# A change to a kernel

A Trainium2 kernel in raw Bass. Each change is traced through the code before it is run; then its result is given, and at the end why.

## The inputs

From the reference program:

~~~python
kernel_name = 'mk_conv_attn_hybrid_d4_conv_nchw96_c62a26'
~~~

The reference program's inputs, by name, type and shape:

~~~text
x: float32 [4, 96, 64, 64]
L0_conv_ln_g: float32 [2, 96]
L0_conv_ln_b: float32 [2, 96]
L0_conv_in_w: float32 [2, 96, 384]
L0_conv_conv_w: float32 [2, 192, 4]
L0_conv_conv_b: float32 [2, 192]
L0_conv_xproj_w: float32 [2, 192, 38]
L0_conv_dt_w: float32 [2, 6, 192]
L0_conv_dt_b: float32 [2, 192]
L0_conv_A_log: float32 [2, 192, 16]
L0_conv_Dp: float32 [2, 192]
L0_conv_out_w: float32 [2, 192, 96]
L0_conv_gp_w: float32 [96, 96]
L0_conv_gp_b: float32 [96]
L0_conv_fus_w: float32 [96, 192]
L0_conv_fus_b: float32 [96]
L0_conv_bn_g: float32 [96]
L0_conv_bn_b: float32 [96]
L1_conv_w3: float32 [96, 1, 3, 3]
L1_conv_b3: float32 [96]
L1_conv_w5: float32 [96, 1, 5, 5]
L1_conv_b5: float32 [96]
L1_conv_w7: float32 [96, 1, 7, 7]
L1_conv_b7: float32 [96]
L1_conv_wf: float32 [96, 288, 1, 1]
L1_conv_bf: float32 [96]
L2_attn_Wqkv: float32 [96, 288]
L2_attn_bqkv: float32 [288]
L2_attn_Wff: float32 [96, 96]
L2_attn_bff: float32 [96]
L2_ffn_W1: float32 [384, 96]
L2_ffn_b1: float32 [384]
L2_ffn_W2: float32 [96, 384]
L2_ffn_b2: float32 [96]
L3_attn_Wqkv: float32 [96, 288]
L3_attn_bqkv: float32 [288]
L3_attn_Wff: float32 [96, 96]
L3_attn_bff: float32 [96]
L3_ffn_W1: float32 [384, 96]
L3_ffn_b1: float32 [384]
L3_ffn_W2: float32 [96, 384]
L3_ffn_b2: float32 [96]
~~~

## The kernel

This version passes the check below. Parts that the changes do not touch are left out, as marked.

~~~python
import numpy as np
import concourse.bass as bass
from concourse import mybir
from contextlib import ExitStack
FP32 = mybir.dt.float32
FP16 = mybir.dt.float16
BF16 = mybir.dt.bfloat16
FP8 = mybir.dt.float8e5
ALU = mybir.AluOpType
ACT = mybir.ActivationFunctionType
AXIS = mybir.AxisListType
BATCH, C, SIDE = 4, 96, 64
TOKENS = SIDE * SIDE
DIN, STATES, TAPS, RANK = 2 * C, 16, 4, 6
CHUNK = 512
CHUNKS = TOKENS // CHUNK
GROUPS = 3
HALF = 64
STEP_UNITS = STATES * GROUPS
H_RING, P_RING, RING = 8, 8, 5
SAVED_AT_ONCE = 4
B_BANKS, Y_BANKS = 4, 2
SUM_LAG = 5
B_LEAD, DECAY_LEAD = 3, 4
POOL_UNITS, POOL_LEAD, B_RING = (19, 23, 27, 31, 35, 47), 4, 2
# ... lines 26 to 32 left out
C_FROM, DT_ROW = DT_AT + 2 * RANK, 2 * BC_ROWS
EPS = 1e-5
LN_EXP_SET = "natural_log_exp_and_others"
ORDER = []
# ... lines 37 to 66 left out
def due(slots, at):
    return [i for i, slot in enumerate(slots) if slot == at]
MEAN, VAR, OUT, X_FIRST, G2, Z_FIRST, PROJ, STEP, STEP2 = range(9)
def bank_uses():
    table, count = {}, [0, 0]
    for w in range(-1, STEPS + 1):
        norm, rest = [MEAN, VAR], [X_FIRST, G2, Z_FIRST, PROJ, STEP, STEP2]
# ... lines 74 to 97 left out
def b_landings(load):
    return sum(2 if POOL_UNITS[i % POOLED] >= 2 * STATES else 1 for i in range(load % B_RING, load + 1, B_RING))
# ... lines 100 to 107 stand in the diff
            @block.sync
            def _(sp):
                for tile, src in pairs:
                    sp.dma_start(tile, src).then_inc(loaded, 16)
                for tile, src, landed in ahead:
                    sp.dma_start(tile, src).then_inc(landed, 16)
                sp.wait_ge(loaded, 16 * len(pairs))
        nc.sync.sem_clear(loaded)
# ... lines 116 to 123 stand in the diff
        identity = sb("identity", [128, 128])
        mean_w = sb("mean_w", [C, C])
# ... lines 126 to 133 left out
        cols = sb("cols", [128, 2, GROUPS, 3])
# ... lines 135 to 164 left out
        prod = sb("prod", [128, P_RING, CHUNK])
        carry = sb("carry", [128, 4, STEP_UNITS])
        bpsum = ctx.enter_context(nc.psum_tensor("bpsum", [128, B_BANKS, CHUNK], FP32))
        ypsum = ctx.enter_context(nc.psum_tensor("ypsum", [128, Y_BANKS, CHUNK], FP32))
        mm = ctx.enter_context(nc.psum_tensor("mm", [128, 2, CHUNK], FP32))
# ... lines 170 to 178 left out
        (x0_loaded, x1_loaded, c0_loaded, c1_loaded, c2_loaded, c3_loaded, b0_loaded, b1_loaded, rows_ready, rows_stored, b_moved,
# ... lines 180 to 184 left out
         bands_clear, bands_set, bands_stored, bands_spread) = sems
        c_loaded = (c0_loaded, c1_loaded, c2_loaded, c3_loaded)
        b_loaded = (b0_loaded, b1_loaded)
        bank_full, bank_read = (bank0_full, bank1_full), (bank0_read, bank1_read)
        x_loaded, f_stored = (x0_loaded, x1_loaded), (f0_stored, f1_stored)
# ... lines 190 to 196 stand in the diff
            (w_x_raw[:, :, :], dram["w_x"]), (w_z[:, :, :], dram["w_z"]),
            (w_proj[:, :, :, 0:BC_ROWS], dram["w_proj"][:, :, :, 0:BC_ROWS]),
            (w_proj[:, :, :, BC_ROWS:DT_ROW], dram["w_proj"][:, :, :, C_FROM:C_FROM + BC_ROWS]),
            (w_proj[:, :, :, DT_ROW:], dram["w_proj"][:, :, :, DT_AT:DT_AT + 2 * RANK]),
            (w_dt[DT_ROW:DT_ROW + 2 * RANK, :, :, :], dram["w_dt"]),
# ... lines 202 to 205 left out
        with nc.semaphore("a_exp") as a_exp, nc.semaphore("picked") as picked, nc.semaphore("w_turned") as w_turned, \
                nc.semaphore("turned_copied") as turned_copied, nc.semaphore("w_folded") as w_folded:
            turned = decay[0:C, 0, 0:2 * 128].rearrange("p (k n) -> p k n", k=2)
            with nc.Block() as block:
# ... lines 210 to 232 left out
                def _(pe):
                    for part in range(2):
                        last = pe.transpose(mm[0:C, 0, 128 * part:128 * part + 128], w_out[:, 1, part, :], identity[:, :])
                    last.then_inc(w_turned, 1)
                    pe.wait_ge(turned_copied, 1)
                    for part in range(2):
                        last = pe.matmul(mm[:, 1, C * part:C * part + C], turned[:, part, :], w_fus[:, :], start=True, stop=True)
                    last.then_inc(w_folded, 1)
                @block.scalar
                def _(act):
                    act.activation(decay_rate[:, :, :, :], decay_rate[:, :, :, :], ACT.Exp).then_inc(a_exp, 1)
                    act.wait_ge(w_turned, 1)
# ... lines 245 to 256 stand in the diff
            nc.sync.sem_clear(picked)
# ... lines 258 to 264 left out
        def broadcast_rows(queue, kind, k, g, first, count, tile, loaded):
            for r0, r1, b in (((0, 128, 0),), ((0, 128, 1),), ((0, HALF, 0), (HALF, 128, 1)))[g]:
                rows = bc_dram[k % 2, kind, b, first:first + count, :].rearrange("s n -> (s n)")
                queue.dma_start(tile[r0:r1], rows.unsqueeze(0).to_broadcast([r1 - r0, count * CHUNK])).then_inc(loaded, 16)
# ... lines 269 to 274 left out
        with nc.Block() as block:
            @block.sync
            def _(sp):
                def load_x(pair, c):
                    sp.dma_start(x_in[pair][:, :, :],
                                 dram["x"][:, 2 * pair:2 * pair + 2, c * CHUNK:c * CHUNK + CHUNK]).then_inc(x_loaded[pair], 16)
# ... lines 281 to 297 left out
                def finish(w):
# ... lines 299 to 301 left out
                    if layer == 1:
                        sp.dma_start(f_dram[:, 2 * pair:2 * pair + 2, (c + 1) * CHUNK:(c + 2) * CHUNK],
# ... lines 304 to 314 stand in the diff
                    load_c(i)
                for w in range(STEPS):
                    for at in range(C_LOADS):
# ... lines 318 to 322 left out
                        if i < STEPS * C_LOADS:
# ... lines 324 to 334 stand in the diff
            def _(pe):
# ... lines 336 to 720 left out
        nc.all_engine_barrier(sem_only=True)
# ... lines 722 to 729 stand in the diff
SQUARE_AFTER, ROOT_AFTER = (5, 3), 5
CENTER_AFTER, VARIANCE_AFTER, SCALE_AFTER = 1, 4, 6
TILE = 128
TILES = TOKENS // TILE
HEADS = 6
HEAD = C // HEADS
HIDDEN = 4 * C
# ... lines 737 to 749 stand in the diff
        wk = sb("wk", [C + 1, 2, C])
        wv = sb("wv", [C + 1, 2, C])
        wff = sb("wff", [C, 2, C])
        bff = sb("bff", [C + 1, 2, C])
        head_mask = sb("head_mask", [C, C])
        w1 = sb("w1", [C, 2, HIDDEN], FP8)
        w2 = sb("w2", [128, 2, THIRDS, C], FP8)
        b1 = sb("b1", [128, 2, THIRDS])
        b2 = sb("b2", [128, 2, 4, C])
# ... lines 759 to 764 stand in the diff
            group_mean = tmp("group_mean", [C, C])
            eps = tmp("eps2", [128, 1])
            scale0 = tmp("scale0", [C, 1])
            shift0 = tmp("shift0", [C, BATCH])
            gp_wt = tmp("gp_wt", [C, C])
            fus2 = tmp("fus2", [C, C])
            gpt = tmp("gpt", [C, 40])
# ... lines 772 to 812 stand in the diff
            const = gpt[:, 20:24]
            shifted = gpt[:, 24:28]
# ... lines 815 to 863 stand in the diff
                        pe.wait_ge(mean_ready, b + 1)
                        pe.matmul(tp[0:C, 0, 480 + b:481 + b], group_mean[:, :], small[:, b, 0:1],
                                  start=True, stop=True).then_inc(pre_mm, 1)
# ... lines 867 to 911 stand in the diff
                                   saturate=False)
                    act.activation(b8[:, 2 * THIRDS:].rearrange("p (l j n) -> p l j n", l=2, j=4), b2[:, :, :, :], ACT.Copy,
                                   saturate=False).then_inc(dev_cast, 1)
# ... lines 915 to 933 stand in the diff
                    def chain(ins):
                        count[0] += 1
# ... lines 936 to 948 stand in the diff
                            return small[:, b, i:i + 1]
                        dve.wait_ge(pre_mm, 2 * b + 1)
                        dve.wait_ge(mean_ready, b + 1)
                        chain(dve.tensor_copy(at(2), mean))
# ... lines 953 to 958 stand in the diff
                        chain(dve.reciprocal(at(6), at(5)))
                        chain(dve.tensor_tensor(at(7), at(2), at(6), ALU.mult))
                        dve.tensor_scalar(at(7), at(7), -1.0, None, ALU.mult).then_inc(gn_ready, 1)
                    for b in range(BATCH):
                        dve.bn_aggr(x_mean[:, b, :], x_stats[:, b, 0:CHUNKS, :].rearrange("p c k -> p (c k)"))
                        last = dve.bn_aggr(f_mean[:, b, :], f_stats[:, b, 1:, :].rearrange("p c k -> p (c k)"))
# ... lines 965 to 970 stand in the diff
                    chain(dve.tensor_tensor(shifted, f_mean[:, :, 0], const, ALU.add))
                    chain(dve.tensor_reduce(mu, shifted, AXIS.X, ALU.add))
                    chain(dve.tensor_scalar(mu, mu, 1.0 / BATCH, None, ALU.mult))
                    chain(dve.tensor_scalar(shifted, shifted, mu, None, ALU.subtract))
                    chain(dve.tensor_tensor(shifted, shifted, shifted, ALU.mult))
                    chain(dve.tensor_tensor(shifted, shifted, f_mean[:, :, 1], ALU.add))
                    chain(dve.tensor_reduce(var, shifted, AXIS.X, ALU.add))
                    dve.tensor_scalar(var, var, 1.0 / BATCH, EPS, ALU.mult, ALU.add).then_inc(var_ready, 1)
                    dve.wait_ge(root_ready, 1)
# ... lines 980 to 1004 stand in the diff
        dev = sb("dev_t", [128, TILES, C])
        haug = sb("haug", [128, 2, TILES, C + 1])
        h_t = sb("h_t", [C + 1, TOKENS])
        h8 = sb("h8", [C, TOKENS], FP8)
# ... lines 1009 to 1013 left out
        out_rows = sb("out_rows", [C, 2, CHUNK])
# ... lines 1015 to 1018 left out
        handles = [ctx.enter_context(nc.semaphore(n)) for n in names]
# ... lines 1020 to 1022 left out
        group_loaded = (group0_loaded, group1_loaded, group2_loaded, group3_loaded)
        out_stored = (out0_stored, out1_stored)
# ... lines 1025 to 1037 left out
        for p in range(PHASES + 1):
# ... lines 1039 to 1050 left out
                fills[MLP_O, p, CHUNKS - 1] = len(fills)
            else:
# ... lines 1053 to 1058 stand in the diff
                def load_group(i):
# ... lines 1060 to 1076 stand in the diff
            def _(pe):
                def fuse(i):
                    if i >= 2:
# ... lines 1080 to 1088 stand in the diff
                    pe.wait_ge(x1_ready, i + 1)
                    for k in range(GROUP_TOKENS // TILE):
                        half, j = divmod(k, 4)
                        last = pe.transpose(convp[:, i % 2, half, j * C:j * C + C], x1[:, i % 2, k * TILE:(k + 1) * TILE],
                                            ident[0:C, 0:C])
                    last.then_inc(rows_full, 1)
                def turn(p, c, kind, rows):
# ... lines 1096 to 1098 left out
                    for j in range(4):
                        last = pe.transpose(tp[0:rows, fill % 2, j * TILE:(j + 1) * TILE], haug[:, p % 2, 4 * c + j, 0:rows],
# ... lines 1101 to 1274 left out
            def _(dve):
                count = [0]
                def chain(ins):
                    count[0] += 1
                    ins.then_inc(dve_step, 1)
                    dve.wait_ge(dve_step, count[0])
# ... lines 1281 to 1293 left out
                def variance(v):
                    dve.wait_ge(ln_squared, v + 1)
                    chain(dve.tensor_reduce(stat[:, 1, :], haug[:, v % 2, :, 0:C], AXIS.X, ALU.add))
                    dve.tensor_scalar(stat[:, 1, :], stat[:, 1, :], 1.0 / C, LN_EPS, ALU.mult, ALU.add).then_inc(ln_var, 1)
                def scale(v):
                    dve.wait_ge(ln_root, v + 1)
                    chain(dve.reciprocal(stat[:, 2, :], stat[:, 2, :]))
                    dve.tensor_tensor(haug[:, v % 2, :, 0:C], dev[:, :, :], stat[:, 2, :].unsqueeze(2).to_broadcast([128, TILES, C]),
                                      ALU.mult).then_inc(ln_ready, 1)
                def add_input(i):
                    dve.wait_ge(conv_full, i + 1)
# ... lines 1305 to 1312 stand in the diff
                        center(p + 1)
                    for i in due(FUSE_PHASE, p):
                        add_input(2 * CONV_GROUPS + i)
# ... lines 1316 to 1318 left out
                    dve.tensor_copy(gram[:, 0, :], mp[0:C + 1, 0, 0:C + 1]).then_inc(gram_step, 1)
                    dve.wait_ge(small_mm, 4 * n + 1)
                    dve.tensor_copy(gram[:, 1, 0:C], mp[0:C + 1, 1, 0:C]).then_inc(gram_step, 1)
                    dve.wait_ge(small_mm, 4 * n + 2)
                    dve.tensor_tensor(gram[0:C, 2, 0:C], mp[0:C, 0, 0:C], head_mask[:, :], ALU.mult).then_inc(gram_step, 1)
# ... lines 1324 to 1329 left out
                    src = residual_of(p)
# ... lines 1331 to 1410 left out
        for g, parts in enumerate(spans):
# ... lines 1412 to 1430 left out
    for g, parts in enumerate(spans):
# ... lines 1432 to 1456 left out
def hybrid_kernel(nc, dram, out):
    f_dram = nc.dram_tensor("fused_map", (C, BATCH, CHUNK + TOKENS), FP32, kind="Internal").ap()
    x0_dram = nc.dram_tensor("x0_biased_map", (C, BATCH, TOKENS), FP32, kind="Internal").ap()
    with nc.sbuf_tensor("x_stats", [C, BATCH, CHUNKS + 1, 6], FP32) as x_stats, \
            nc.sbuf_tensor("f_stats", [C, BATCH, CHUNKS + 1, 6], FP32) as f_stats:
# ... lines 1462 to 1468 left out
    dram = {k[3:]: nc.dram_tensor(k, a.shape, mybir.dt.from_np(a.dtype), kind="ExternalInput").ap()
            for k, a in arrays.items()}
# ... lines 1471 to 1474 left out
~~~

## The check

Each version is built for the chip and then run in the instruction-level simulator with its race detector on. The run must end, and the outputs must be finite and agree with the reference within bounds. A version can fail by a data race, a semaphore race, a deadlock, NaN or inf, wrong values, a read of memory that it has not written, or a refusal by the build. The simulator fills memory that was never written with NaN and refuses most reads of bytes that still belong to an earlier tile.

## Change 1, to the kernel above

~~~diff
--- before.py
+++ after.py
@@ -100,8 +100,12 @@
 def c_landings(load):
     return sum(2 if i % C_LOADS >= 2 * C_LOADS // GROUPS else 1 for i in range(load % C_RING, load + 1, C_RING))
 SIDES = (3, 5, 7)
-TAP_AT, TAPS_ALL = (0, 3, 8), 15
-SPREAD_AT = (9, 13)
+ROW_BLOCKS, BLOCK_ROWS, EDGE = 4, 16, 3
+PATCH_ROWS, HALF_SIDE = BLOCK_ROWS + 2 * EDGE, SIDE // 2
+HALF_ROW = HALF_SIDE + EDGE
+PATCH, PATCH_OUT = 4 * PATCH_ROWS, 2 * BLOCK_ROWS * len(SIDES)
+TAP_ROWS, TAP_COLS = PATCH_ROWS + BLOCK_ROWS - 1, 9
+SPREAD_AT = 9
 def load_all(nc, pairs, ahead):
     with nc.semaphore("setup_loaded") as loaded:
         with nc.Block() as block:
@@ -116,8 +120,8 @@
         nc.all_engine_barrier(sem_only=True)
 def mamba_phase(nc, dram, f_dram, x_stats, f_stats):
     bc_dram = nc.dram_tensor("bc_map", (2, 2, 2, STATES, CHUNK), FP32, kind="Internal").ap()
-    tap_dram = nc.dram_tensor("tap_bands", (C, 2 * SIDE, TAPS_ALL), FP32, kind="Internal").ap()
-    dram["band_rows"] = nc.dram_tensor("band_rows", (C, SIDE, SIDE, TAPS_ALL), FP32, kind="Internal").ap()
+    tap_dram = nc.dram_tensor("tap_map", (C, TAP_COLS, TAP_ROWS * len(SIDES)), FP32, kind="Internal").ap()
+    dram["patch_rows"] = nc.dram_tensor("patch_rows", (PATCH, C, 2, PATCH_OUT), FP32, kind="Internal").ap()
     with ExitStack() as ctx:
         def sb(name, shape, dtype=FP32):
             return ctx.enter_context(nc.sbuf_tensor(name, shape, dtype))
@@ -190,7 +194,8 @@
         spare = states[0:C, :, :].rearrange("p r n -> p (r n)")
         conv_rows = spare[:, 0:2 * TAPS * DIN].rearrange("p (l k n) -> p l k n", l=2, k=TAPS)
         w_x_raw = spare[:, 2 * TAPS * DIN:2 * TAPS * DIN + 2 * DIN].rearrange("p (l n) -> p l n", l=2)
-        bands = prod[0:C, 0:4, :].rearrange("p r n -> p (r n)")[:, 0:2 * SIDE * TAPS_ALL].rearrange("p (q j) -> p q j", j=TAPS_ALL)
+        taps = prod[0:C, 0:2, :].rearrange("p r n -> p (r n)")[:, 0:TAP_COLS * TAP_ROWS * len(SIDES)] \
+            .rearrange("p (q r k) -> p q r k", q=TAP_COLS, k=len(SIDES))
         dw_taps = zpre[0:C, 0, 0:sum(side * side for side in SIDES)]
         load_all(nc, [
             (dw_taps, dram["dw"]), (identity[:, :], dram["identity"]), (mean_w[:, :], dram["mean_w"]),
@@ -245,12 +250,13 @@
                     act.activation(turned, mm[0:C, 0, 0:2 * 128].rearrange("p (k n) -> p k n", k=2), ACT.Copy).then_inc(turned_copied, 1)
                 @block.gpsimd
                 def _(pool):
-                    pool.memset(bands, 0.0).then_inc(bands_clear, 1)
+                    pool.memset(taps, 0.0).then_inc(bands_clear, 1)
                     pool.wait_ge(bands_clear, 1)
                     first = 0
                     for k, side in enumerate(SIDES):
                         for ky in range(side):
-                            pool.tensor_copy(bands[:, SIDE - 1 + side // 2 - ky, TAP_AT[k]:TAP_AT[k] + side],
+                            left = EDGE + 1 - side // 2
+                            pool.tensor_copy(taps[:, left:left + side, TAP_ROWS - 1 - BLOCK_ROWS - EDGE + 1 + side // 2 - ky, k],
                                              dw_taps[:, first:first + side]).then_inc(bands_set, 1)
                             first += side
             nc.sync.sem_clear(a_exp)
@@ -304,11 +310,16 @@
                                      fused[pair][:, :, :]).then_inc(f_stored[pair], 16)
                     elif c + 1 < CHUNKS:
                         load_x(pair, c + 1)
-                def spread_bands(row):
-                    sp.dma_start(dram["band_rows"][:, row, :, :].rearrange("c m j -> c (m j)"),
-                                 tap_dram[:, SIDE - 1 - row:2 * SIDE - 1 - row, :].rearrange("c m j -> c (m j)")).then_inc(bands_spread, 16)
+                def spread_taps(i):
+                    q, co = divmod(i, 2)
+                    t, at = divmod(q, 4)
+                    width, kinds = BLOCK_ROWS * len(SIDES), len(SIDES)
+                    window = bass.AP(tap_dram.tensor, ((q + 1 - co) * TAP_ROWS + PATCH_ROWS - 1) * kinds,
+                                     [[TAP_COLS * TAP_ROWS * kinds, C], [-kinds, PATCH_ROWS], [1, width]])
+                    sp.dma_start(dram["patch_rows"][PATCH_ROWS * at:PATCH_ROWS * (at + 1), :, t, width * co:width * (co + 1)]
+                                 .rearrange("r c m -> c r m"), window).then_inc(bands_spread, 16)
                 sp.wait_ge(bands_set, sum(SIDES))
-                sp.dma_start(tap_dram.rearrange("c q j -> c (q j)"), bands.rearrange("c q j -> c (q j)")).then_inc(bands_stored, 16)
+                sp.dma_start(tap_dram.rearrange("c q j -> c (q j)"), taps.rearrange("c q r k -> c (q r k)")).then_inc(bands_stored, 16)
                 store_rows(0)
                 move_b(0)
                 for i in range(C_RING):
@@ -324,11 +335,11 @@
                             load_c(i)
                         if at == SP_AT and w >= 1:
                             finish(w)
-                        for i in due(SPREAD_AT, at):
+                        if at == SPREAD_AT and w < 16:
                             sp.wait_ge(bands_stored, 16)
-                            spread_bands(2 * w + i)
+                            spread_taps(w)
                 finish(STEPS)
-                sp.wait_ge(bands_spread, 16 * SIDE)
+                sp.wait_ge(bands_spread, 16 * 16)
                 for pair in range(2):
                     sp.wait_ge(f_stored[pair], 16 * CHUNKS)
             @block.tensor
@@ -722,8 +733,9 @@
 CONV_GROUPS = 4
 GROUP_ROWS = SIDE // CONV_GROUPS
 GROUP_TOKENS = TOKENS // CONV_GROUPS
-PAIRS = C // 2
-W_RING, I_RING, O_RING, G_RING = 3, 4, 3, 4
+W_CHANNELS, IMAGE_SIZE = 4, 2 * PATCH_ROWS * BATCH * ROW_BLOCKS * HALF_ROW
+X0_STORE_AT = (12, 32, 52, 72)
+W_RING, I_RING, O_RING, G_RING = 3, 4, 4, 4
 PHASES = 4 * BATCH
 OUT_PHASE = (8, 9, 16, 16)
 FUSE_PHASE = (1, 2, 3, 4, 4, 5, 6, 7)
@@ -737,13 +749,14 @@
 THIRDS = HIDDEN // 128
 GN_EPS, LN_EPS = 1e-5, 1e-5
 def batch_phase(nc, dram, f_dram, x0_dram, x_stats, f_stats, out):
-    img_dram = nc.dram_tensor("normed_map", (C, SIDE, BATCH, SIDE), FP32, kind="Internal").ap()
-    dw_dram = nc.dram_tensor("depthwise_map", (C, SIDE, BATCH, 3, SIDE), FP32, kind="Internal").ap()
+    img_dram = nc.dram_tensor("normed_map", (C * IMAGE_SIZE + 1,), FP32, kind="Internal").ap()
+    img_of = img_dram[0:C * IMAGE_SIZE].rearrange("(c f r b n) -> c f r b n", c=C, f=2, r=PATCH_ROWS, b=BATCH)
+    dw_dram = nc.dram_tensor("depthwise_map", (C, BATCH, PATCH_OUT, ROW_BLOCKS * HALF_SIDE), FP32, kind="Internal").ap()
     with ExitStack() as ctx:
         def sb(name, shape, dtype=FP32):
             return ctx.enter_context(nc.sbuf_tensor(name, shape, dtype))
         ident = sb("ident", [128, 128])
-        vecs = sb("vecs", [C, 9])
+        vecs = sb("vecs", [C, 8 + BATCH])
         GP_B, FUS_B, BN_G, BN_B, BF, B3, B5, B7, CONV_B = range(9)
         wf = sb("wf", [C, 3, C])
         wq_t = sb("wq_t", [C, 2, C + 1])
@@ -759,6 +772,7 @@
         convp = ctx.enter_context(nc.psum_tensor("convp", [128, 2, 2, CHUNK], FP32))
         tp = ctx.enter_context(nc.psum_tensor("tp", [128, 2, CHUNK], FP32))
         mp = ctx.enter_context(nc.psum_tensor("mp", [128, 2, CHUNK], FP32))
+        banks = convp[:, :, :, :].rearrange("p i h n -> p (i h) n")
         with ExitStack() as prep:
             def tmp(name, shape, dtype=FP32):
                 return prep.enter_context(nc.sbuf_tensor(name, shape, dtype))
@@ -772,41 +786,40 @@
             w1_32 = tmp("w1_32", [C, 2, HIDDEN])
             w2_32 = tmp("w2_32", [128, 2, THIRDS, C])
             b8 = tmp("b8", [128, 2 * THIRDS + 2 * 4 * C], FP8)
-            x0 = tmp("x0", [C, 2, TOKENS])
-            work = tmp("work", [C, 2, TOKENS])
+            x0 = tmp("x0", [C, BATCH, TOKENS])
+            fmap = tmp("fmap", [C, 2, TOKENS])
+            padded = tmp("padded", [C, 2, 2, PATCH_ROWS, ROW_BLOCKS, HALF_ROW])
             xb_stats = tmp("xb_stats", [C, BATCH, CHUNKS, 6])
             small = tmp("small", [C, BATCH, 8])
-            bands = tmp("band_w", [128, W_RING, 128, TAPS_ALL])
-            image = tmp("image", [128, I_RING, BATCH, SIDE])
-            sums = tmp("dw_sums", [128, O_RING, BATCH, 3, SIDE])
+            patch_w = tmp("patch_w", [PATCH, W_RING, W_CHANNELS, 2, PATCH_OUT])
+            image = tmp("image", [PATCH, I_RING, BATCH * ROW_BLOCKS, HALF_ROW])
+            sums = tmp("dw_sums", [PATCH_OUT, O_RING, BATCH, ROW_BLOCKS * HALF_SIDE])
             names = ["dve_step", "sums_ready", "gp_full", "gp_ready", "const_full", "var_ready", "root_ready", "bias_full",
-                     "dev_cast", "const_ready", "fx0_loaded", "fx1_loaded", "f_scaled", "x0_added", "x0_stored", "img_stored",
-                     "mean_ready", "square_ready", "pre_mm", "gn_var", "gn_root", "gn_ready", "norm_ready",
-                     "bands0_loaded", "bands1_loaded", "bands2_loaded", "zeroed",
+                     "dev_cast", "const_ready", "first_loaded", "rest_loaded", "fx0_loaded", "fx1_loaded", "fx2_loaded", "fx3_loaded",
+                     "x0_added", "x0_stored", "img_stored",
+                     "mean_ready", "square_ready", "pre_mm", "gn_var", "gn_root", "gn_ready", "norm_ready", "zeroed",
+                     "patch0_loaded", "patch1_loaded", "patch2_loaded",
                      "image0_loaded", "image1_loaded", "image2_loaded", "image3_loaded",
-                     "conv_done", "evicted", "sums0_stored", "sums1_stored", "sums2_stored"]
+                     "conv_done", "evicted", "sums0_stored", "sums1_stored", "sums2_stored", "sums3_stored"]
             handles = [prep.enter_context(nc.semaphore(n)) for n in names]
             (dve_step, sums_ready, gp_full, gp_ready, const_full, var_ready, root_ready, bias_full,
-             dev_cast, const_ready, fx0_loaded, fx1_loaded, f_scaled, x0_added, x0_stored, img_stored,
-             mean_ready, square_ready, pre_mm, gn_var, gn_root, gn_ready, norm_ready,
-             bands0_loaded, bands1_loaded, bands2_loaded, zeroed,
+             dev_cast, const_ready, first_loaded, rest_loaded, fx0_loaded, fx1_loaded, fx2_loaded, fx3_loaded,
+             x0_added, x0_stored, img_stored,
+             mean_ready, square_ready, pre_mm, gn_var, gn_root, gn_ready, norm_ready, zeroed,
+             patch0_loaded, patch1_loaded, patch2_loaded,
              image0_loaded, image1_loaded, image2_loaded, image3_loaded,
-             conv_done, evicted, sums0_stored, sums1_stored, sums2_stored) = handles
-            fx_loaded = (fx0_loaded, fx1_loaded)
-            bands_loaded = (bands0_loaded, bands1_loaded, bands2_loaded)
+             conv_done, evicted, sums0_stored, sums1_stored, sums2_stored, sums3_stored) = handles
+            fx_loaded = (fx0_loaded, fx1_loaded, fx2_loaded, fx3_loaded)
+            patch_loaded = (patch0_loaded, patch1_loaded, patch2_loaded)
             image_loaded = (image0_loaded, image1_loaded, image2_loaded, image3_loaded)
-            sums_stored = (sums0_stored, sums1_stored, sums2_stored)
-            def fx_of(b):
-                return [(work[:, b % 2, :], f_dram[:, b, CHUNK:], fx_loaded[b % 2]),
-                        (x0[:, b % 2, :], dram["x"][:, b, 0:TOKENS], fx_loaded[b % 2])]
-            load_all(nc, [
-                (ident[:, :], dram["identity"]), (vecs[:, 0:8], dram["vecs"]), (group_mean[:, :], dram["group_mean"]),
-                (wf[:, :, :], dram["wf_t"]), (gp_wt[:, :], dram["gp_wt"]), (fus2[:, :], dram["w_fus2"]),
-                (wq_t[:, :, :], dram["wq_t"]), (wk[:, :, :], dram["wk"]), (wv[:, :, :], dram["wv"]),
-                (wff[:, :, :], dram["wff"]), (bff[:, :, :], dram["bff"]),
-                (head_mask[:, :], dram["head_mask"]), (w1_32[:, :, :], dram["w1"]), (w2_32[:, :, :, :], dram["w2"]),
-                (b1[:, :, :], dram["b1"]), (b2[:, :, :, :], dram["b2"]),
-            ], fx_of(0) + fx_of(1))
+            sums_stored = (sums0_stored, sums1_stored, sums2_stored, sums3_stored)
+            first = [(gp_wt[:, :], dram["gp_wt"]), (vecs[:, 0:8], dram["vecs"]), (fus2[:, :], dram["w_fus2"]),
+                     (group_mean[:, :], dram["group_mean"])]
+            rest = [(ident[:, :], dram["identity"]), (wf[:, :, :], dram["wf_t"]),
+                    (wq_t[:, :, :], dram["wq_t"]), (wk[:, :, :], dram["wk"]), (wv[:, :, :], dram["wv"]),
+                    (wff[:, :, :], dram["wff"]), (bff[:, :, :], dram["bff"]),
+                    (head_mask[:, :], dram["head_mask"]), (w1_32[:, :, :], dram["w1"]), (w2_32[:, :, :, :], dram["w2"]),
+                    (b1[:, :, :], dram["b1"]), (b2[:, :, :, :], dram["b2"])]
             x_mean = gpt[:, 0:8].rearrange("p (b k) -> p b k", b=BATCH)
             f_mean = gpt[:, 8:16].rearrange("p (b k) -> p b k", b=BATCH)
             gp = gpt[:, 16:20]
@@ -815,49 +828,64 @@
             mu = gpt[:, 32:33]
             var = gpt[:, 33:34]
             root = gpt[:, 34:35]
+            conv_b = gpt[:, 35:36]
             with nc.Block() as block:
                 @block.sync
                 def _(sp):
-                    def load_bands(p):
-                        if p >= W_RING:
-                            sp.wait_ge(conv_done, p - W_RING + 1)
-                        for a in range(2):
-                            half = slice(SIDE * a, SIDE * a + SIDE)
-                            sp.dma_start(bands[half, p % W_RING, half, :].rearrange("h m j -> h (m j)"),
-                                         dram["band_rows"][2 * p + a, :, :, :].rearrange("h m j -> h (m j)")).then_inc(bands_loaded[p % W_RING], 16)
-                    def load_image(p):
-                        if p >= I_RING:
-                            sp.wait_ge(conv_done, p - I_RING + 1)
-                        sp.dma_start(image[:, p % I_RING, :, :].rearrange("p b w -> p (b w)"),
-                                     img_dram[2 * p:2 * p + 2, :, :, :].rearrange("c h b w -> (c h) (b w)")).then_inc(image_loaded[p % I_RING], 16)
-                    for p in range(W_RING):
-                        load_bands(p)
+                    def load_patches(j):
+                        if j >= W_RING:
+                            sp.wait_ge(conv_done, W_CHANNELS * (j - W_RING + 1))
+                        sp.dma_start(patch_w[:, j % W_RING, :, :, :].rearrange("p c t m -> p (c t m)"),
+                                     dram["patch_rows"][:, W_CHANNELS * j:W_CHANNELS * (j + 1), :, :]
+                                     .rearrange("p c t m -> p (c t m)")).then_inc(patch_loaded[j % W_RING], 16)
+                    def load_image(c):
+                        if c >= I_RING:
+                            sp.wait_ge(conv_done, c - I_RING + 1)
+                        for e in range(2):
+                            flat = slice(c * IMAGE_SIZE + e, (c + 1) * IMAGE_SIZE + e)
+                            sp.dma_start(image[2 * PATCH_ROWS * e:2 * PATCH_ROWS * (e + 1), c % I_RING, :, :].rearrange("p n i -> p (n i)"),
+                                         img_dram[flat].rearrange("(r n) -> r n", r=2 * PATCH_ROWS)).then_inc(image_loaded[c % I_RING], 16)
+                    for tile, src in first:
+                        sp.dma_start(tile, src).then_inc(first_loaded, 16)
+                    def load_f(b):
+                        sp.dma_start(fmap[:, b % 2, :], f_dram[:, b, CHUNK:]).then_inc(fx_loaded[b], 16)
+                    def load_x(b):
+                        sp.dma_start(x0[:, b, :], dram["x"][:, b, 0:TOKENS]).then_inc(fx_loaded[b], 16)
+                    load_f(0)
+                    load_x(0)
+                    load_f(1)
+                    load_x(1)
+                    load_x(2)
+                    for b in range(2, BATCH):
+                        sp.wait_ge(x0_added, b - 1)
+                        load_f(b)
+                        if b + 1 < BATCH:
+                            load_x(b + 1)
+                    for tile, src in rest:
+                        sp.dma_start(tile, src).then_inc(rest_loaded, 16)
+                    for j in range(W_RING):
+                        load_patches(j)
                     for b in range(BATCH):
-                        sp.wait_ge(x0_added, b + 1)
-                        sp.dma_start(x0_dram[:, b, :], x0[:, b % 2, :]).then_inc(x0_stored, 16)
-                        sp.wait_ge(norm_ready, b + 1)
-                        sp.dma_start(img_dram[:, :, b, :], work[:, b % 2, :].rearrange("c (h w) -> c h w", w=SIDE)).then_inc(img_stored, 16)
-                        if b + 2 < BATCH:
-                            sp.wait_ge(x0_stored, 16 * (b + 1))
-                            sp.wait_ge(img_stored, 16 * (b + 1))
-                            for tile, src, landed in fx_of(b + 2):
-                                sp.dma_start(tile, src).then_inc(landed, 16)
-                    sp.wait_ge(img_stored, 16 * BATCH)
-                    for p in range(I_RING):
-                        load_image(p)
-                    for p in range(PAIRS):
-                        if p + W_RING < PAIRS:
-                            load_bands(p + W_RING)
-                        if p + I_RING < PAIRS:
-                            load_image(p + I_RING)
+                        for phase in range(2):
+                            sp.wait_ge(norm_ready, 2 * b + phase + 1)
+                            sp.dma_start(img_of[:, phase, :, b, :],
+                                         padded[:, b % 2, phase, :, :, :].rearrange("c r n i -> c r (n i)")).then_inc(img_stored, 16)
+                    sp.wait_ge(img_stored, 32 * BATCH)
+                    for c in range(I_RING):
+                        load_image(c)
+                    for c in range(C):
+                        if c % W_CHANNELS == W_CHANNELS - 1 and c // W_CHANNELS + W_RING < C // W_CHANNELS:
+                            load_patches(c // W_CHANNELS + W_RING)
+                        if c + I_RING < C:
+                            load_image(c + I_RING)
+                        for b in due(X0_STORE_AT, c):
+                            sp.dma_start(x0_dram[:, b, :], x0[:, b, :]).then_inc(x0_stored, 16)
                     sp.wait_ge(x0_stored, 16 * BATCH)
                 @block.tensor
                 def _(pe):
+                    pe.wait_ge(first_loaded, 16 * len(first))
                     pe.wait_ge(sums_ready, 1)
                     pe.matmul(tp[0:C, 1, 0:4], gp_wt[:, :], x_mean[:, :, 0], start=True, stop=True).then_inc(gp_full, 1)
-                    for k, col in enumerate((B3, B5, B7)):
-                        last = pe.matmul(tp[0:C, 0, 0:1], wf[:, k, :], vecs[:, col:col + 1], start=k == 0, stop=k == 2)
-                    last.then_inc(bias_full, 1)
                     pe.wait_ge(gp_ready, 1)
                     pe.matmul(mp[0:C, 1, 0:4], fus2[:, :], gp, start=True, stop=True).then_inc(const_full, 1)
                     for b in range(BATCH):
@@ -867,45 +895,48 @@
                         pe.wait_ge(square_ready, b + 1)
                         pe.matmul(mp[0:C, 1, 480 + b:481 + b], group_mean[:, :], small[:, b, 1:2],
                                   start=True, stop=True).then_inc(pre_mm, 1)
-                    pe.wait_ge(zeroed, 1)
-                    for p in range(PAIRS):
-                        pe.wait_ge(bands_loaded[p % W_RING], 32 * (p // W_RING + 1))
-                        pe.wait_ge(image_loaded[p % I_RING], 16 * (p // I_RING + 1))
-                        if p >= 2:
-                            pe.wait_ge(evicted, p - 1)
-                        flat = convp[:, p % 2, :, :].rearrange("p e n -> p (e n)")
-                        for k, side in enumerate(SIDES):
-                            pad = side // 2
-                            into = flat[:, k * BATCH * SIDE:(k + 1) * BATCH * SIDE].rearrange("p (b w) -> p b w", b=BATCH)
-                            for i, kx in enumerate([pad] + [kx for kx in range(side) if kx != pad]):
-                                left, right = max(0, pad - kx), min(SIDE, SIDE + pad - kx)
-                                last = pe.matmul(into[:, :, left:right], bands[:, p % W_RING, :, TAP_AT[k] + kx],
-                                                 image[:, p % I_RING, :, left + kx - pad:right + kx - pad],
-                                                 start=i == 0, stop=i == side - 1)
+                    pe.wait_ge(rest_loaded, 16 * len(rest))
+                    for k, col in enumerate((B3, B5, B7)):
+                        last = pe.matmul(mp[0:C, 0, 0:1], wf[:, k, :], vecs[:, col:col + 1], start=k == 0, stop=k == 2)
+                    last.then_inc(bias_full, 1)
+                    for c in range(C):
+                        j = c // W_CHANNELS
+                        pe.wait_ge(patch_loaded[j % W_RING], 16 * (j // W_RING + 1))
+                        pe.wait_ge(image_loaded[c % I_RING], 32 * (c // I_RING + 1))
+                        if c >= 4:
+                            pe.wait_ge(evicted, c - 3)
+                        for t in range(2):
+                            last = pe.matmul(banks[0:PATCH_OUT, c % 4, :].rearrange("m (n i) -> m n i", i=HALF_SIDE),
+                                             patch_w[:, j % W_RING, c % W_CHANNELS, t, :],
+                                             image[:, c % I_RING, :, 2 * t:2 * t + HALF_SIDE], start=t == 0, stop=t == 1)
                         last.then_inc(conv_done, 1)
                 @block.scalar
                 def _(act):
-                    def scale_fused(b):
-                        act.wait_ge(fx_loaded[b % 2], 32 * (b // 2 + 1))
-                        act.activation(work[:, b % 2, :], work[:, b % 2, :], ACT.Identity, scale=scale0[:, :],
-                                       bias=shift0[:, b:b + 1]).then_inc(f_scaled, 1)
                     def normalise(b):
                         act.wait_ge(gn_var, b + 1)
                         act.activation(small[:, b, 5:6], small[:, b, 4:5], ACT.Sqrt).then_inc(gn_root, 1)
                         act.wait_ge(gn_ready, b + 1)
-                        act.activation(work[:, b % 2, :], x0[:, b % 2, :], ACT.Identity, scale=small[:, b, 6:7],
-                                       bias=small[:, b, 7:8]).then_inc(norm_ready, 1)
+                        act.wait_ge(zeroed, 1)
+                        if b >= 2:
+                            act.wait_ge(img_stored, 32 * (b - 1))
+                        rows = x0[:, b, :].rearrange("c (n r w) -> c r n w", n=ROW_BLOCKS, w=SIDE)
+                        scale, bias = small[:, b, 6:7], small[:, b, 7:8]
+                        for phase in range(2):
+                            cols = slice(1 - phase, SIDE, 2)
+                            into = padded[:, b % 2, phase, :, :, 2 - phase:2 - phase + HALF_SIDE]
+                            act.activation(into[:, EDGE:EDGE + BLOCK_ROWS, :, :], rows[:, :, :, cols], ACT.Identity, scale=scale, bias=bias)
+                            act.activation(into[:, 0:EDGE, 1:, :], rows[:, BLOCK_ROWS - EDGE:, :ROW_BLOCKS - 1, cols], ACT.Identity,
+                                           scale=scale, bias=bias)
+                            act.activation(into[:, EDGE + BLOCK_ROWS:, :ROW_BLOCKS - 1, :], rows[:, 0:EDGE, 1:, cols], ACT.Identity,
+                                           scale=scale, bias=bias).then_inc(norm_ready, 1)
+                    act.wait_ge(first_loaded, 16 * len(first))
                     act.wait_ge(gp_full, 1)
                     act.activation(gp, tp[0:C, 1, 0:4], ACT.Relu, bias=vecs[:, GP_B:GP_B + 1]).then_inc(gp_ready, 1)
                     act.wait_ge(var_ready, 1)
                     act.activation(root, var, ACT.Sqrt).then_inc(root_ready, 1)
-                    act.wait_ge(const_ready, 1)
-                    scale_fused(0)
-                    scale_fused(1)
                     for b in range(BATCH):
                         normalise(b)
-                        if b + 2 < BATCH:
-                            scale_fused(b + 2)
+                    act.wait_ge(rest_loaded, 16 * len(rest))
                     act.activation(w1[:, :, :], w1_32[:, :, :], ACT.Copy, saturate=False)
                     act.activation(w2[:, :, :, :], w2_32[:, :, :, :], ACT.Copy, saturate=False)
                     act.activation(b8[:, 0:2 * THIRDS].rearrange("p (l k) -> p l k", l=2), b1[:, :, :], ACT.Copy,
@@ -915,19 +946,17 @@
                     act.wait_ge(dev_cast, 1)
                     act.activation(b1[:, :, :], b8[:, 0:2 * THIRDS].rearrange("p (l k) -> p l k", l=2), ACT.Copy)
                     act.activation(b2[:, :, :, :], b8[:, 2 * THIRDS:].rearrange("p (l j n) -> p l j n", l=2, j=4), ACT.Copy)
-                    for p in range(PAIRS):
-                        act.wait_ge(conv_done, p + 1)
-                        if p >= O_RING:
-                            act.wait_ge(sums_stored[p % O_RING], 16 * (p // O_RING))
-                        flat = convp[:, p % 2, :, :].rearrange("p e n -> p (e n)")
-                        act.activation(sums[:, p % O_RING, :, :, :],
-                                       flat[:, 0:3 * BATCH * SIDE].rearrange("p (k b w) -> p b k w", k=3, b=BATCH),
+                    for c in range(C):
+                        act.wait_ge(conv_done, c + 1)
+                        if c >= O_RING:
+                            act.wait_ge(sums_stored[c % O_RING], 16 * (c // O_RING))
+                        act.activation(sums[:, c % O_RING, :, :], banks[0:PATCH_OUT, c % 4, :].rearrange("m (b n) -> m b n", b=BATCH),
                                        ACT.Copy).then_inc(evicted, 1)
-                        act.wait_ge(evicted, p + 1)
-                        act.dma_start(dw_dram[2 * p:2 * p + 2, :, :, :, :].rearrange("c h b k w -> (c h) (b k w)"),
-                                      sums[:, p % O_RING, :, :, :].rearrange("p b k w -> p (b k w)")).then_inc(sums_stored[p % O_RING], 16)
+                        act.wait_ge(evicted, c + 1)
+                        act.dma_start(dw_dram[c, :, :, :].rearrange("b m n -> m b n"),
+                                      sums[:, c % O_RING, :, :]).then_inc(sums_stored[c % O_RING], 16)
                     for i in range(O_RING):
-                        act.wait_ge(sums_stored[i], 16 * (PAIRS // O_RING))
+                        act.wait_ge(sums_stored[i], 16 * (C // O_RING))
                 @block.vector
                 def _(dve):
                     count = [0]
@@ -936,13 +965,15 @@
                         ins.then_inc(dve_step, 1)
                         dve.wait_ge(dve_step, count[0])
                     def add_residual(b):
-                        dve.wait_ge(f_scaled, b + 1)
-                        dve.tensor_tensor(x0[:, b % 2, :], x0[:, b % 2, :], work[:, b % 2, :], ALU.add).then_inc(x0_added, 1)
+                        dve.wait_ge(fx_loaded[b], 32)
+                        dve.scalar_tensor_tensor(x0[:, b, :], fmap[:, b % 2, :], scale0[:, :], x0[:, b, :],
+                                                 ALU.mult, ALU.add).then_inc(x0_added, 1)
                         dve.wait_ge(x0_added, b + 1)
                         for c in range(CHUNKS):
-                            last = dve.bn_stats(xb_stats[:, b, c, :], x0[:, b % 2, c * CHUNK:(c + 1) * CHUNK])
+                            last = dve.bn_stats(xb_stats[:, b, c, :], x0[:, b, c * CHUNK:(c + 1) * CHUNK])
                         chain(last)
-                        dve.bn_aggr(small[:, b, 0:2], xb_stats[:, b, :, :].rearrange("p c k -> p (c k)")).then_inc(mean_ready, 1)
+                        chain(dve.bn_aggr(small[:, b, 0:2], xb_stats[:, b, :, :].rearrange("p c k -> p (c k)")))
+                        dve.tensor_tensor(small[:, b, 0:1], small[:, b, 0:1], shift0[:, b:b + 1], ALU.add).then_inc(mean_ready, 1)
                     def group_norm(b):
                         mean, mean_sq = tp[0:C, 0, 480 + b:481 + b], mp[0:C, 1, 480 + b:481 + b]
                         def at(i):
@@ -953,6 +984,7 @@
                         chain(dve.tensor_tensor(at(3), at(0), at(2), ALU.subtract))
                         chain(dve.tensor_tensor(at(3), at(3), at(3), ALU.mult))
                         dve.tensor_tensor(at(1), at(1), at(3), ALU.add).then_inc(square_ready, 1)
+                        chain(dve.tensor_tensor(at(2), at(2), shift0[:, b:b + 1], ALU.subtract))
                         dve.wait_ge(pre_mm, 2 * b + 2)
                         dve.tensor_scalar(at(4), mean_sq, GN_EPS, None, ALU.add).then_inc(gn_var, 1)
                         dve.wait_ge(gn_root, b + 1)
@@ -965,6 +997,7 @@
                     last.then_inc(sums_ready, 1)
                     dve.memset(eps[:, :], GN_EPS)
                     dve.wait_ge(sums_ready, 1)
+                    dve.wait_ge(first_loaded, 16 * len(first))
                     dve.wait_ge(gp_ready, 1)
                     dve.wait_ge(const_full, 1)
                     chain(dve.tensor_scalar(const, mp[0:C, 1, 0:4], vecs[:, FUS_B:FUS_B + 1], None, ALU.add))
@@ -980,25 +1013,23 @@
                     chain(dve.reciprocal(scale0[:, :], root))
                     chain(dve.tensor_tensor(scale0[:, :], scale0[:, :], vecs[:, BN_G:BN_G + 1], ALU.mult))
                     chain(dve.tensor_scalar(const, const, mu, None, ALU.subtract))
+                    dve.tensor_scalar(shift0[:, :], const, scale0[:, :], vecs[:, BN_B:BN_B + 1], ALU.mult, ALU.add).then_inc(const_ready, 1)
+                    dve.wait_ge(const_ready, 1)
+                    for b in range(BATCH):
+                        add_residual(b)
+                        group_norm(b)
                     dve.wait_ge(bias_full, 1)
-                    dve.tensor_tensor(vecs[:, CONV_B:CONV_B + 1], tp[0:C, 0, 0:1], vecs[:, BF:BF + 1], ALU.add)
-                    dve.tensor_scalar(shift0[:, :], const, scale0[:, :], vecs[:, BN_B:BN_B + 1], ALU.mult, ALU.add).then_inc(const_ready, 1)
-                    add_residual(0)
-                    for b in range(BATCH):
-                        if b == 0:
-                            add_residual(1)
-                        group_norm(b)
-                        if 2 <= b + 1 < BATCH:
-                            add_residual(b + 1)
+                    chain(dve.tensor_tensor(conv_b, mp[0:C, 0, 0:1], vecs[:, BF:BF + 1], ALU.add))
+                    dve.tensor_scalar(vecs[:, CONV_B:CONV_B + BATCH], shift0[:, :], conv_b, None, ALU.add)
                 @block.gpsimd
                 def _(pool):
-                    for a in range(2):
-                        last = pool.memset(bands[SIDE * a:SIDE * a + SIDE, :, SIDE - SIDE * a:2 * SIDE - SIDE * a, :], 0.0)
+                    for i in range(2):
+                        last = pool.memset(padded[:, i, :, :, :, :].rearrange("c f r n i -> c (f r n i)"), 0.0)
                     last.then_inc(zeroed, 1)
             nc.sync.sem_clear(range(handles[0].num, handles[-1].num + 1))
             nc.all_engine_barrier(sem_only=True)
         x0_group = sb("x0_group", [C, G_RING, GROUP_TOKENS])
-        parts = sb("dw_parts", [C, G_RING, GROUP_ROWS, 3, SIDE])
+        parts = sb("dw_parts", [C, G_RING, 2, ROW_BLOCKS, 3, ROW_BLOCKS * HALF_SIDE])
         x1 = sb("x1", [C, 2, GROUP_TOKENS])
         t_next = sb("t_next", [128, 2, TILES, C])
         t = sb("t", [128, 2, TILES, C])
@@ -1053,6 +1084,8 @@
                 for kind in (ATT_T, ATT_O):
                     for c in range(CHUNKS):
                         fills[kind, p, c] = len(fills)
+        def rows_of(tensor, b, row, count):
+            return tensor[:, b, :].rearrange("c (n r w) -> c n (r w)", n=ROW_BLOCKS, w=SIDE)[:, :, row * SIDE:(row + count) * SIDE]
         with nc.Block() as block:
             @block.sync
             def _(sp):
@@ -1060,17 +1093,21 @@
                     b, g = divmod(i, CONV_GROUPS)
                     if i >= G_RING:
                         sp.wait_ge(x1_ready, i - G_RING + 1)
-                    r = slice(g * GROUP_ROWS, (g + 1) * GROUP_ROWS)
-                    sp.dma_start(parts[:, i % G_RING, :, :, :].rearrange("c h k w -> c h (k w)"),
-                                 dw_dram[:, r, b, :, :].rearrange("c h k w -> c h (k w)")).then_inc(group_loaded[i % G_RING], 16)
-                    sp.dma_start(x0_group[:, i % G_RING, :],
-                                 x0_dram[:, b, g * GROUP_TOKENS:(g + 1) * GROUP_TOKENS]).then_inc(group_loaded[i % G_RING], 16)
+                    width = ROW_BLOCKS * 3
+                    sp.dma_start(parts[:, i % G_RING, :, :, :, :].rearrange("c o j k n -> c o (j k n)"),
+                                 dw_dram[:, b, :, :].rearrange("c (o j) n -> c o j n", o=2)[:, :, width * g:width * (g + 1), :]
+                                 .rearrange("c o j n -> c o (j n)")).then_inc(group_loaded[i % G_RING], 16)
+                    sp.dma_start(x0_group[:, i % G_RING, :].rearrange("c (n w) -> c n w", n=ROW_BLOCKS),
+                                 rows_of(x0_dram, b, 4 * g, 4)).then_inc(group_loaded[i % G_RING], 16)
                 for i in range(BATCH * CONV_GROUPS):
                     load_group(i)
                 for b in range(BATCH):
                     for c in range(CHUNKS):
                         sp.wait_ge(t_taken, fills[OUT_T, b, c] + 1)
-                        sp.dma_start(out[b, :, c * CHUNK:(c + 1) * CHUNK], out_rows[:, c % 2, :]).then_inc(out_stored[c % 2], 16)
+                        g, half = divmod(c, 2)
+                        blocks = rows_of(out.rearrange("b c n -> c b n"), b, 4 * g, 4)
+                        sp.dma_start(blocks[:, 2 * half:2 * half + 2, :],
+                                     out_rows[:, c % 2, :].rearrange("c (n w) -> c n w", n=2)).then_inc(out_stored[c % 2], 16)
                 for i in range(2):
                     sp.wait_ge(out_stored[i], 16 * BATCH * CHUNKS // 2)
             @block.tensor
@@ -1080,9 +1117,9 @@
                         pe.wait_ge(rows_taken, i - 1)
                     pe.wait_ge(group_loaded[i % G_RING], 32 * (i // G_RING + 1))
                     for half in range(2):
-                        r = slice(half * (GROUP_ROWS // 2), (half + 1) * (GROUP_ROWS // 2))
                         for k in range(3):
-                            last = pe.matmul(convp[0:C, i % 2, half, :], wf[:, k, :], parts[:, i % G_RING, r, k, :],
+                            last = pe.matmul(convp[0:C, i % 2, half, :], wf[:, k, :],
+                                             parts[:, i % G_RING, half, :, k, :].rearrange("c j (n i) -> c n j i", n=ROW_BLOCKS),
                                              start=k == 0, stop=k == 2)
                     last.then_inc(conv_full, 1)
                 def turn_rows(i):
@@ -1305,8 +1342,14 @@
                     dve.wait_ge(group_loaded[i % G_RING], 32 * (i // G_RING + 1))
                     if i >= 2:
                         dve.wait_ge(rows_full, i - 1)
-                    dve.scalar_tensor_tensor(x1[:, i % 2, :], convp[0:C, i % 2, :, :].rearrange("c h n -> c (h n)"),
-                                             vecs[:, CONV_B:CONV_B + 1], x0_group[:, i % G_RING, :], ALU.add, ALU.add).then_inc(x1_ready, 1)
+                    bias = CONV_B + i // CONV_GROUPS
+                    for half in range(2):
+                        cols = slice(1 - half, SIDE, 2)
+                        last = dve.scalar_tensor_tensor(
+                            x1[:, i % 2, :].rearrange("c (n w) -> c n w", w=SIDE)[:, :, cols],
+                            convp[0:C, i % 2, half, :].rearrange("c (n w) -> c n w", w=HALF_SIDE), vecs[:, bias:bias + 1],
+                            x0_group[:, i % G_RING, :].rearrange("c (n w) -> c n w", w=SIDE)[:, :, cols], ALU.add, ALU.add)
+                    last.then_inc(x1_ready, 1)
                 def attention(p):
                     n, (b, layer, _) = nth(p), phase_of(p)
                     if p + 1 < PHASES:
~~~

### Trace

1. Hunks in order.
- Constants: `TAP_ROWS` = 22+16-1 = 37, `TAP_COLS` = 9, `PATCH` = 88, `PATCH_OUT` = 96, `HALF_ROW` = 35, `SPREAD_AT` = 9.
- Mamba phase: `tap_map`, `patch_rows`; `taps` as a view of `prod`; 16 calls of `spread_taps`.
- Batch phase: flat `img_dram`, new `dw_dram` layout, `banks` over `convp`, `padded`, `patch_w`, `image`, `sums`, renamed semaphores.
- Loads move from `load_all` into the block, with `first_loaded`, `rest_loaded` and four `fx*_loaded`.
- ACT, DVE, PE and Pool streams are rewritten; `shift0` moves into the later bias.
- Last block: `parts`, `rows_of`, `fuse`, `add_input` and the output DMA use a new row and column order.

2. Does `taps` fit? 9*37*3 = 999 elements, against 2*512 = 1024 in `prod[0:C, 0:2, :]`. The row index is 37-1-16-3+1 + side//2 - ky = 18 + side//2 - ky. For side 7 it runs from 21 down to 15, inside 37. The column `left = EDGE + 1 - side // 2` places tap kx at column 4 + off, where off = kx - side//2; for side 7 that is columns 1 to 7. Pool waits on `bands_clear` before the copies, and SP waits for sum(SIDES) = 15. This part holds.

3. Is the `spread_taps` window right? For patch row r it starts at tap row 21-r and takes 48 elements, so output row j gets tap row 21-r+j, between 0 and 36. Setting that to 18 + side//2 - ky gives r-3 = j + ky - side//2, the correct image row. The `w < 16` test gives 16 calls, matching `16 * 16`; the old 2 calls per step and 64 rows imply 32 steps, so all 16 are reached. The column used is q+1-co, with q = 4t + at.

4. Which padded column does each patch partition hold? In `padded`, phase 0 takes `slice(1 - phase, SIDE, 2)`, the odd image columns, from position 2. Column 1+2k sits at i = 2+k, so column+3 = 2i. Phase 1 takes even columns from position 1; column 2k sits at i = 1+k, so column+3 = 2i+1. Hence padded column p = 2i + phase.

`load_image` puts a copy shifted by e at partitions 44e onward, with phase inside e, so at = 2e + phase. The matmul reads `2 * t:2 * t + HALF_SIDE`. Output index i therefore meets p = 2i + 4t + 2e + phase = 2i + q.

5. Which output column does each co produce? A nonzero tap needs q+1-co = 4 + off, so q = 3 + co + off. Then p = 2i + 3 + co + off, and the image column is p-3 = 2i + co + off. So co = 0 gives even output columns 2i, and co = 1 gives odd columns 2i+1. Trial: centre tap, co = 0, i = 0 gives q = 3, p = 3, image column 0. Right for output column 0.

6. Does that parity survive to the end? `spread_taps` stores co at `width * co`, so m = 48*co + 3*j + k. The eviction keeps m. `load_group` splits m by "(o j)" with o = 2, so o = co. `fuse` writes `convp[0:C, i % 2, half, :]` from `parts[:, i % G_RING, half, ...]`, so half = co, in order n, j, i. Group g takes m rows 12g to 12g+11, that is j = 4g to 4g+3, and `rows_of(x0_dram, b, 4 * g, 4)` takes the same rows of each block. Rows agree.

Columns: `add_input` has `cols = slice(1 - half, SIDE, 2)`. For half 0 this is 1, 3, ..., 63, while the bank holds columns 0, 2, ..., 62. For half 1 it is the even columns, while the bank holds odd ones. `x0_group` uses the same `cols` as the destination, so the residual is right and the conv part is not: x1 column 1 gets the conv value of column 0, and column 0 that of column 1. The same expression was right in `normalise`, where phase 0 really is the odd columns; here half is co.

7. Could a later step undo the swap? `turn_rows` transposes x1 in token order, and the output DMA uses `rows_of` with whole rows of 64 columns, reordering rows only. No printed line exchanges column pairs. Every pair of every row and channel is affected for all 16 groups.

8. Remaining places: bias and normalisation. `x0` now omits `shift0`; the mean adds it, at(2) subtracts it after `square_ready`, and `vecs[:, CONV_B:CONV_B + BATCH]` adds it back per batch with `bias = CONV_B + i // CONV_GROUPS`, columns 8 to 11. Consistent.

9. Rings. PE at c >= 4 waits for `evicted` >= c-3, which frees bank c%4. Images wait for 32 per round, patches for 16. Reload waits are `conv_done` >= c-3 and 4*(j-2), both covering the old readers. `sums_stored` ends at 16*24. `load_f(2)` and `load_f(3)` wait for `x0_added` 1 and 2; DVE reaches those without needing SP's later work. No cycle appears.

10. `img_stored`: ACT at b = 2 waits for 32, but SP may already have issued batch 1's stores on the same semaphore, since it waits only for `norm_ready`. The Trainium skill's DMA page warns that two DMAs in flight on one semaphore can fill a count early. This is a possible race on the `padded` slot, dependent on batch 0's store still running when batch 1's is issued.

11. Unwritten tail: `img_dram[C * IMAGE_SIZE]` has no writer and is copied by c = 95, e = 1 into column 34. The matmul reads columns 0 to 33 only, so it does not reach a sum.

12. Space: `x0` 65536, `fmap` 32768, `padded` 49280, `patch_w` 9216, `image` 8960 and `sums` 8192 bytes, about 174 KB, plus some 20 KB of the rest, under the roughly 208 KiB usable. The matmul operands are K = 88, M = 96, N = 512, one bank.

13. Weighing: the `img_stored` sharing is possible on some schedules, and the unwritten element feeds no sum. The column swap in `add_input` is certain on every schedule and keeps values finite. The forecast is a run to the end with outputs that differ from the reference.

Verdict before the run: it gives wrong values (chance of passing: 5 in 100).

### Result

The version failed with a semaphore race.

~~~text
SemaphoreRace: Activation (I-36462) waits for semaphore $177 img_stored >= 32, which can be met by SP (I-35580) (incremented it to 16), SP (I-35582) (incremented it to 32) and also by SP (I-35584) (incremented it to 48), SP (I-35586) (incremented it to 64): on hardware the wait may pass after either.
~~~

## Trying a fix

Step 10: SP `I-35580` and `I-35582` are the counted batch 0 stores, `I-35584` and `I-35586` batch 1's. SP must collect earlier `img_stored` increments before issuing another batch, which also orders batch 3's wait for 64. Step 6's separate swap needs `slice(half, SIDE, 2)`.

~~~diff
--- before.py
+++ after.py
@@ -867,4 +867,6 @@
                         load_patches(j)
                     for b in range(BATCH):
+                        if b:
+                            sp.wait_ge(img_stored, 32 * b)
                         for phase in range(2):
                             sp.wait_ge(norm_ready, 2 * b + phase + 1)
@@ -1345,5 +1347,5 @@
                     bias = CONV_B + i // CONV_GROUPS
                     for half in range(2):
-                        cols = slice(1 - half, SIDE, 2)
+                        cols = slice(half, SIDE, 2)
                         last = dve.scalar_tensor_tensor(
                             x1[:, i % 2, :].rearrange("c (n w) -> c n w", w=SIDE)[:, :, cols],
~~~

Every uncounted `img_stored` increment now follows the increments that ACT counts. SP waits only for stores already issued, so no cycle arises, and no semaphore or space is added. Half 0 then lands on even columns and half 1 on odd ones. The remaining risk is a hidden fault: the unwritten last element of `img_dram` is copied, though no matmul reads it, and the rewritten later streams have not yet been shown to run. A pass is more likely than not. Chance of passing: 77 in 100.

The patched version produced NaN or inf.

~~~text
NonfiniteError: normed_map has 1 nan elements, 0.004058441558441558%
~~~

### A second try, on top of the first

The `img_stored` race is gone and now shows the fault that it hid; step 11 was wrong that the unwritten tail is harmless. The message names one NaN in a read of `normed_map`. Its share, 0.004058 percent, is one in 24640, and `IMAGE_SIZE` is 2*22*4*4*35 = 24640, so the read is one shifted channel window. For `c` = 95 and `e` = 1, `flat` ends at `C * IMAGE_SIZE + 1` and takes the extra element that change 1 added; `img_of` stops before it, so nothing writes it. That the matmul skips column 34 does not excuse the DMA's read. One repair is to write the element before `load_image`. A zero lies in `padded` phase 0, column 0, which Pool clears and ACT never overwrites. Storing it after the batch loop lets the final wait count 16 more. Other windows end in written elements.

~~~diff
--- before.py
+++ after.py
@@ -873,5 +873,7 @@
                             sp.dma_start(img_of[:, phase, :, b, :],
                                          padded[:, b % 2, phase, :, :, :].rearrange("c r n i -> c r (n i)")).then_inc(img_stored, 16)
-                    sp.wait_ge(img_stored, 32 * BATCH)
+                    sp.dma_start(img_dram[C * IMAGE_SIZE:C * IMAGE_SIZE + 1].rearrange("(r n) -> r n", r=1),
+                                 padded[0:1, 0, 0, 0, 0, 0:1]).then_inc(img_stored, 16)
+                    sp.wait_ge(img_stored, 32 * BATCH + 16)
                     for c in range(I_RING):
                         load_image(c)
~~~

All 24640 elements of the last window are then written and finite. SP issues the extra store after `norm_ready` reaches 8, which is after ACT's waits for 32 and 64, so its increment cannot meet either. The final count is 8 stores plus 1, or 144. The source is zeroed before `norm_ready` can rise. The new risk is the one-element access pattern; beyond it stand the convolution and last block, which no run has yet reached. A pass is likely. Chance of passing: 85 in 100.

The patched version passed the check.

The passing run shows the last NaN gone and the ring order accepted. The column change was tested by neither run alone, and the patched version was not run on a chip. The race and the NaN that the messages report are both gone. On a chip the unwritten element would reach no sum, so the last patch satisfies the check's rule on unwritten memory and changes no output. SP's wait gives up the overlap of one batch's stores with the next's. The second forecast's "the convolution and last block, which no run has yet reached" is half false: the window of channel 95 loads only after `conv_done` reaches 92. The second try's "step 11 was wrong that the unwritten tail is harmless" overstates: step 11 said only that the element does not reach a sum, and that holds.

## Why change 1 failed

The deciding rule is the message's, backed by the Trainium skill's DMA page: a wait must not be reachable by increments of DMAs in flight on its semaphore other than those it means. An increment that the wait did not count is safe when it is ordered after the wait, or after the increments that the wait counted.

In the kernel before the change SP ran `sp.wait_ge(img_stored, 16 * (b + 1))` after the stores of batches 0 and 1, so no later store was in flight at those waits.

A chip could be harmed: the page says that completion is not FIFO per issuing engine, and that early engine completions of a later DMA can fill the count. ACT could then overwrite `padded` slot 0 while batch 0's store still reads it. That is not run.

The second fault has its own rule: a plain DMA reads every element of its source, and the check refuses such a read of memory that was not written, whether or not a later instruction uses the copy. Before the change `img_dram` had no padding element, and each load read whole channels that the stores had filled.

The trace in hindsight. Step 10 found the first fault, and step 13 misranked it. Step 10 called it "dependent on batch 0's store still running when batch 1's is issued", and step 13 put it below a fault "certain on every schedule". That assumed the checker needs a bad schedule to occur. The check lists a semaphore race as a failure in its own right, and the printed code orders nothing between batch 0's completion and batch 1's issue. ACT also reaches the wait in the block before the one that computes the outputs, so it is met before any comparison. Step 13's forecast of a run to the end, and the verdict of wrong values, therefore named the wrong failure.

Step 11 saw the unwritten element and rightly said that it reaches no sum, but it asked only what the matmul reads. The run after the first try failed at the copy itself, so step 13 was wrong to weigh that element as nothing.

The column swap of step 6 is supported by the code: half is co, and co = 0 holds even columns, while `cols = slice(1 - half, SIDE, 2)` picks odd ones. Its effect on the failing version is not run. The patched version uses `cols = slice(half, SIDE, 2)`.

To carry over. When a change lets one queue issue the next slot's DMA without waiting for the previous one, check that each wait on a shared semaphore can be reached only by the DMAs it means; a count that others in flight can fill is a fault whatever the schedule. When a window is shifted past the end of its data, check that every element that the copy reads is written, not only those that the arithmetic uses.
